# A change to a kernel

A Trainium2 kernel in raw Bass. Each change is traced through the code before it is run; then its result is given, and at the end why.

## The inputs

From the reference program:

~~~python
kernel_name = 'mk_xattn_ffn_d1_seqx_r4_665f51'
~~~

The reference program's inputs, by name, type and shape:

~~~text
x: float32 [16, 256, 256]
ctx_1024: float32 [16, 256, 256]
L0_xattn_Wq: float32 [256, 256]
L0_xattn_bq: float32 [256]
L0_xattn_Wk: float32 [256, 256]
L0_xattn_bk: float32 [256]
L0_xattn_Wv: float32 [256, 256]
L0_xattn_bv: float32 [256]
L0_ffn_Wg: float32 [256, 8]
L0_ffn_W1: float32 [8, 256, 1024]
L0_ffn_b1: float32 [8, 1024]
L0_ffn_W2: float32 [8, 1024, 256]
L0_ffn_b2: float32 [8, 256]
~~~

## The kernel

This version passes the check below. Parts that the changes do not touch are left out, as marked.

~~~python
import math
from contextlib import ExitStack
import numpy as np
import concourse.bass as bass
from concourse import mybir
F32 = mybir.dt.float32
F16 = mybir.dt.float16
BF16 = mybir.dt.bfloat16
I32 = mybir.dt.int32
ALU = mybir.AluOpType
ACT = mybir.ActivationFunctionType
AX = mybir.AxisListType
P = 128
def build(nc, x_d, ctx_d, wq_d, bq_d, wk_d, bk_d, wv_d, bv_d, wg_d, w1_d, b1_d, w2_d, b2_d, out_d):
    B, S, D = x_d.shape
    E, _, FF = w1_d.shape
    N = B * S
    K = max(N * 2 // E, 1)
    NT = N // P
    TP = 4
    NP = NT // TP
    PAIR = TP * P
    DC = D // P
    FC = FF // P
    KT = K // P
    SC = S // P
    EPS = 1e-5
    XS = 4.0
    AS = 16.0
    QS = XS * AS
    PS = 4096.0
    LIFT = PS * QS
    FS = 256.0
    SCORE = 1.0 / (XS * QS * math.sqrt(D))
    HI_ROUNDS, LO_ROUNDS = 8, 7
    LO_BITS = 2 * LO_ROUNDS
    STEP = [float(4 ** (HI_ROUNDS - 1 - r)) for r in range(HI_ROUNDS)] + [4.0 ** -(r + 1) for r in range(LO_ROUNDS)]
    ROUNDS = len(STEP)
    HOTS = 4
    KEEP = 5
    EARLY = 4
    ST_X1 = 4
    NOWHERE = float(N)
    LAST = B * S // P // 4 - 2
    with ExitStack() as stack:
        def sb(name, shape, dt=F32):
            return stack.enter_context(nc.sbuf_tensor(name, shape, dt))
        def sem(name):
            return stack.enter_context(nc.semaphore(name))
        rows_d = nc.dram_tensor("rows_d", [N, D + E], F32).ap()
# ... lines 51 to 54 left out
        onesf = sb("onesf", [P, P])
        pick = sb("pick", [P, E])
        order16 = sb("order16", [P, 4, P], BF16)
        iota16 = sb("iota16", [P, P, NT], BF16)
        iota8 = sb("iota8", [P, NT, KT])
        tileno = sb("tileno", [P, NT, KT])
        partno = sb("partno", [P, 1])
        mhalf = sb("mhalf", [P, TP])
        eps = sb("eps", [P, TP])
        act_tick = sb("act_tick", [P, 1]); dve_tick = sb("dve_tick", [P, 4]); pool_tick = sb("pool_tick", [P, KT + 1])
        w_hi = sb("w_hi", [P, DC, D], F16)
        w_lo = sb("w_lo", [P, DC, D], F16)
        wg = sb("wg", [P, DC, E])
        wgc = sb("wgc", [P, DC, E])
# ... lines 69 to 81 left out
        xn = sb("xn", [P, TP, D])
        xn2 = sb("xn2", [P, 2, TP, D])
        xrow = sb("xrow", [P, TP, 2, D], F16)
        st1 = sb("st1", [P, 2, 6]); st2 = sb("st2", [P, 2, 6]); st2L = sb("st2L", [P, 2, 2, 6])
        rstd1 = sb("rstd1", [P, TP]); nmr1 = sb("nmr1", [P, TP])
        rstd2 = sb("rstd2", [P, TP]); rstd2L = sb("rstd2L", [P, 2, TP]); nmr2L = sb("nmr2L", [P, 2, TP])
        xT = [sb(f"xT{i}", [P, DC, PAIR], F16) for i in "hl"]
        cT = [sb(f"cT{i}", [P, DC, PAIR], F16) for i in "hl"]
        gT = [sb(f"gT{i}", [P, DC, PAIR], F16) for i in "hl"]
# ... lines 91 to 95 left out
        logit = sb("logit", [P, NT, E])
        gate = sb("gate", [P, NT, E])
        HT = NT // 2
# ... lines 99 to 116 left out
        place = sb("place", [P, 2, NT, E])
        pos = sb("pos", [P, NT, E], I32)
        loi = sb("loi", [P, NT, E], I32); hii = sb("hii", [P, NT, E], I32)
        lo_e = sb("lo_e", [P, NT], BF16)
        hi_e = sb("hi_e", [P, NT])
        oneh = sb("oneh", [P, P, NT], BF16)
        inhi = sb("inhi", [P, NT, KT])
        val = sb("val", [P, NT, 2, KT], BF16)
        idp = sb("idp", [P, 2, KT])
# ... lines 126 to 149 left out
        bank = [stack.enter_context(nc.psum_tensor(f"bank{i}", [P, 2, 512], F32)) for i in range(4)]
        A_, B_, C_, D_ = bank
        rowT16 = [a.bitcast(F16)[:, 0:4 * P] for a in (C_[:, 0, :], C_[:, 1, :], D_[:, 1, :], C_[:, 0, :])]
        names = """ld_x0 ld_x1 ld_wqk ld_wv ld_wg ld_b ld_bv ld_b2 ld_c0 ld_c1 const0 const1 const2 const3 and_s same_s
            w_hi_s w_lo_s b_tr b_col wqk_tr wq_sum_s bq_s wq_off_s wqc_s wqc_hi wqc_lo wk_hi wk_lo
            m_mm m_hi m_lo u_mm ub_s wgc_s
            ln1_st ln1_var ln1_rstd ln1_mr ln1_nmr xn_rdy xbv wg_hi_s wg_lo_s
            x_tr x_hi x_lo c_tr c_hi c_lo g_mm g_hi g_lo v_mm v_hi v_lo
            s_mm s_max s_nb s_exp s_ri p_tr p_hi p_lo o_mm o_ev
            ln2_st ln2_var ln2_rstd late_st late_var late_rstd ln2_nmr xn2_pool xn2_rdy row_hi row_lo row_t st_x1 st_xn
            x2_tr x2_ev l_mm l_ev
            gate_r st_gate key_tr key_ev srch_c kint_s khi_s klo_s krel_s thr_s thr3_s srch_cmp srch_act srch_mm t12i_s tshl_s kth_s half_s
            kq_s kq_mm above_s tot_s pref_mm pos_a pos_s split_i early_s
# ... lines 163 to 167 left out
        def phase_a(body):
            for n in range(NP + 2):
                body(n, n)
        def runs(n, k, shift):
            return 0 <= k - shift < NP
        LD_X, LD_C = (s["ld_x0"], s["ld_x1"]), (s["ld_c0"], s["ld_c1"])
        def landed(n):
            return 16 * (n // 2 + 1)
        def half(a, h):
            return a[:, :, h * 2 * P:(h + 1) * 2 * P]
        def by_half(b, h):
            return b[:, h, :].rearrange("p (c k) -> p c k", c=2)
        def tiles(n):
            return bass.ds(n * TP, TP)
# ... lines 182 to 195 left out
            def body(n, k):
                if n + 2 < NP:
                    sp.wait_ge(s["c_tr"], n + 1)
                    sp.dma_start(ctx[:, n % 2], cv[:, tiles(n + 2), :]).then_inc(LD_C[n % 2], 16)
                    sp.wait_ge(s["ln1_st"], 2 * (n + 1))
                    sp.dma_start(xres[:, tiles(n + 2), :], xv[:, tiles(n + 2), :]).then_inc(LD_X[n % 2], 16)
                if k == 3:
                    sp.dma_start(w1r[:, :, :], w1_d[0].rearrange("(c p) f -> p c f", p=P)).then_inc(s["ld_w1"], 16)
                if k == NP - 2:
                    sp.dma_start(w2r[:, :, :], w2_d[0].rearrange("(c p) f -> p c f", p=P)).then_inc(s["ld_w2"], 16)
                if runs(n, k, 2):
                    sp.wait_ge(s["row_lo"], TP * (n - 1))
                    if n - 2 < LAST:
                        if n >= 3:
                            sp.wait_ge(s["l_mm"], n - 2)
                        for t in range(TP):
                            sp.dma_start_transpose(x2T[:, :, t * P:(t + 1) * P], xrow[:, t].rearrange("p a d -> p (a d)")).then_inc(s["row_t"], 16)
                    sp.dma_start(rv[:, tiles(n - 2), 0:D], xrow[:].rearrange("p t a d -> p t (a d)").bitcast(F32)).then_inc(s["st_xn"], 16)
# ... lines 214 to 230 left out
            def next_w1(e):
                sp.wait_ge(s["w1_lo_s"], 4 * e)
                sp.dma_start(w1r[:, :, :], w1_d[e].rearrange("(c p) f -> p c f", p=P)).then_inc(s["ld_w1"], 16)
# ... lines 234 to 246 left out
        def _(pool):
# ... lines 248 to 263 left out
            pool.iota(tileno[:], [[1, NT], [0, KT]], base=0, channel_multiplier=0,
                      allow_small_or_imprecise_dtypes=True).then_inc(s["const2"], 1)
            pool.iota(partno[:], [[0, 1]], base=0, channel_multiplier=1,
                      allow_small_or_imprecise_dtypes=True).then_inc(s["const2"], 1)
            pool.memset(lift[:], math.log(LIFT)).then_inc(s["const2"], 1)
            def pairs_of(a, h=None):
                v4 = a[:].rearrange("p (a b) -> p a b", a=2)
                return v4 if h is None else v4[:, h:h + 1]
            def ln1_scale(n):
                pool.wait_ge(s["ln1_st"], 2 * (n + 1))
                if n:
                    pool.wait_ge(s["xn_rdy"], TP * n)
                pool.tensor_scalar(pairs_of(rstd1), st1[:, :, 2:6:3], 1.0 / D, EPS, ALU.mult, ALU.add).then_inc(s["ln1_var"], 1)
                pool.wait_ge(s["ln1_var"], n + 1)
                pool.tensor_tensor(rstd1[:], rstd1[:], mhalf[:], ALU.pow).then_inc(s["ln1_rstd"], 1)
                pool.wait_ge(s["ln1_rstd"], n + 1)
                pool.tensor_tensor(pairs_of(nmr1), st1[:, :, 1:6:3], pairs_of(rstd1), ALU.mult).then_inc(s["ln1_mr"], 1)
                pool.wait_ge(s["ln1_mr"], n + 1)
                pool.tensor_scalar(nmr1[:], nmr1[:], -1.0, 1.0, ALU.mult, ALU.add).then_inc(s["ln1_nmr"], 1)
            def late_rstd(m):
                i = m - LAST
                pool.wait_ge(s["late_st"], 2 * (i + 1))
                pool.tensor_scalar(pairs_of(rstd2L[:, i]), st2L[:, i, :, 2:6:3], 1.0 / (D * XS * XS), EPS / (XS * XS), ALU.mult, ALU.add).then_inc(s["late_var"], 1)
                pool.wait_ge(s["late_var"], i + 1)
                pool.tensor_tensor(rstd2L[:, i], rstd2L[:, i], mhalf[:], ALU.pow).then_inc(s["late_rstd"], 1)
            def add_bv(n):
                pool.wait_ge(s["xn_rdy"], TP * (n + 1))
                pool.tensor_tensor(xres[:, tiles(n), :], xres[:, tiles(n), :], bv_bc[:].unsqueeze(1).broadcast_to([P, TP, D]), ALU.add).then_inc(s["xbv"], 1)
            def split_rows(m, meanwhile=None):
                if m >= 1:
                    pool.wait_ge(s["st_xn"], 16 * m)
                    pool.wait_ge(s["row_t"], 16 * TP * min(m, LAST))
                if m < LAST:
                    pool.tensor_copy(xrow[:, :, 0, :], xn2[:, m % 2]).then_inc(s["row_hi"], TP)
                else:
                    for t in range(TP):
                        pool.tensor_copy(xrow[:, t, 0, :], xn2[:, m % 2, t]).then_inc(s["row_hi"], 1)
                if meanwhile:
                    meanwhile(m + 1)
                pool.wait_ge(s["row_hi"], TP * (m + 1))
                if m < LAST:
                    pool.tensor_tensor(xrow[:, :, 1, :], xn2[:, m % 2], xrow[:, :, 0, :], ALU.subtract).then_inc(s["row_lo"], TP)
                else:
                    for t in range(TP):
                        pool.tensor_tensor(xrow[:, t, 1, :], xn2[:, m % 2, t], xrow[:, t, 0, :], ALU.subtract).then_inc(s["row_lo"], 1)
            def normed_rows(m):
                pool.wait_ge(s["ln2_st"], 2 * (m + 1))
                pool.tensor_scalar(pairs_of(rstd2), st2[:, :, 2:6:3], 1.0 / (D * XS * XS), EPS / (XS * XS), ALU.mult, ALU.add).then_inc(s["ln2_var"], 1)
                pool.wait_ge(s["ln2_var"], m + 1)
                pool.tensor_tensor(rstd2[:], rstd2[:], mhalf[:], ALU.pow).then_inc(s["ln2_rstd"], 1)
                pool.wait_ge(s["ln2_rstd"], m + 1)
                for t in range(TP):
                    pool.tensor_scalar(xn2[:, m % 2, t], xres[:, m * TP + t], st2[:, t // 2, 1 + 3 * (t % 2):2 + 3 * (t % 2)], rstd2[:, t:t + 1],
                                       ALU.subtract, ALU.mult).then_inc(s["xn2_pool"], 1)
                pool.wait_ge(s["xn2_pool"], TP * (m + 1))
                split_rows(m)
            pool.wait_ge(s["const1"], 5)
            ln1_scale(0)
            pool.iota(iota16[:], [[1, P], [0, NT]], base=0, channel_multiplier=0,
                      allow_small_or_imprecise_dtypes=True).then_inc(s["const3"], 1)
            ln1_scale(1)
            pool.wait_ge(s["ld_bv"], 16)
            add_bv(0)
            pool.tensor_copy(ident16[:], ident[:]).then_inc(s["ident16_s"], 1)
# ... lines 328 to 332 left out
            pool.memset(gain[:, 0:HI_ROUNDS + 2:HI_ROUNDS + 1, 3:4], 0.0)
            pool.memset(c128[:], 128.0).then_inc(s["srch_c"], 1)
            def body(n, k):
                if runs(n, k, -1) and k != 0:
                    ln1_scale(n + 1)
                if runs(n, k, 2) and n - 2 < LAST:
                    normed_rows(n - 2)
                if runs(n, k, -1):
                    add_bv(n + 1)
                if n == NP:
                    late_rstd(LAST)
                    pool.wait_ge(s["xn2_rdy"], TP)
                    split_rows(LAST, late_rstd)
                if n == NP + 1:
                    pool.wait_ge(s["xn2_rdy"], 2 * TP)
                    split_rows(LAST + 1)
# ... lines 349 to 387 left out
        def _(act):
            def hi(dst, src, mm, done, count, scale=1.0, bias=0.0, func=ACT.Identity):
                act.wait_ge(s[mm], count)
                act.activation(dst, src, func, bias=bias, scale=scale).then_inc(s[done], 1)
# ... lines 392 to 404 left out
            def x1_evict(m):
                for h in range(2):
                    act.wait_ge(s["x2_tr"], 2 * (m - LAST) + h + 1)
                    act.activation(half(x1T[m - LAST], h), by_half(C_, h), ACT.Copy).then_inc(s["x2_ev"], 1)
            def evict_v(n):
                if n < NP - 1:
                    act.wait_ge(s["v_mm"], n + 1)
                    act.activation(v[0][:, n % 2], D_[:].rearrange("p a (b d) -> p (a b) d", d=D), ACT.Identity).then_inc(s["v_hi"], 1)
                else:
                    for h in range(2):
                        act.wait_ge(s["v_mm"], n + 1 + h)
                        act.activation(v[0][:, n % 2, 2 * h:2 * h + 2], D_[:, h, :].rearrange("p (b d) -> p b d", d=D), ACT.Identity).then_inc(s["v_hi"], 1)
            def w1_hi(e, c):
                act.activation(w1[0][:, c], w1r[:, c], ACT.Copy, scale=FS).then_inc(s["w1_hi_s"], 1)
# ... lines 419 to 431 left out
            evict_v(0)
            def body(n, k):
                if runs(n, k, 0):
                    hi(xT[0][:], C_[:], "x_tr", "x_hi", n + 1, scale=XS)
                    if k == 0:
                        act.wait_ge(s["ub_s"], 1)
                    for c in range(DC):
                        act.wait_ge(s["g_mm"], DC * n + c + 1)
                        act.activation(gT[0][:, c, :], A_[:, c, :], ACT.Identity, bias=ub[:, c:c + 1]).then_inc(s["g_hi"], 1)
                if k == 0:
                    act.wait_ge(s["ld_wg"], 16)
                    act.activation(wg16[:, :, 0:E], wg[:], ACT.Copy, scale=AS).then_inc(s["wg_hi_s"], 1)
                    act.wait_ge(s["const2"], 5)
                if n == NP - 1:
                    evict_v(n)
                if runs(n, k, 1):
                    for h in range(2):
                        hi(half(pT[0], h), by_half(B_, h), "p_tr", "p_hi", 2 * (n - 1) + h + 1, scale=PS / LIFT)
                if runs(n, k, -1):
                    apply_ln1(n + 1)
                if runs(n, k, 0) and 0 < n < NP - 1:
                    evict_v(n)
                if runs(n, k, -1):
                    hi(cT[0][:], B_[:], "c_tr", "c_hi", n + 2, scale=XS)
                if n in (NP - 3, NP - 2):
                    act.wait_ge(s["ld_w1"], 16)
                    w1_hi(0, n - (NP - 3))
                if k >= NP:
                    x1_evict(n - 2)
                    if n == NP:
                        act.activation(act_tick[:], eps[:, 0:1], ACT.Sigmoid)
                    apply_ln2(n - 2)
                if runs(n, k, 0):
                    if k != 0:
                        act.wait_ge(s["p_tr"], 2 * n)
                        act.wait_ge(s["s_ri"], n)
                    for h in range(2):
                        act.wait_ge(s["s_max"], 2 * n + h + 1)
                        act.activation(nbias[:, 2 * h:2 * h + 2], nmax[:, 2 * h:2 * h + 2], ACT.Identity, bias=lift[:], scale=SCORE).then_inc(s["s_nb"], 1)
                        act.wait_ge(s["s_nb"], 2 * n + h + 1)
                        for t in range(2 * h, 2 * h + 2):
                            act.activation(prob[:, t, :], D_[:, t // 2, (t % 2) * S:(t % 2 + 1) * S], ACT.Exp,
                                           bias=nbias[:, t:t + 1], scale=SCORE,
                                           accum_out=rsum[:, t:t + 1]).then_inc(s["s_exp"], 1)
# ... lines 476 to 538 left out
        def _(dve):
            def stats(n, st, a, h):
                dve.bn_stats(st[:, h, :], xres[:, n * TP + 2 * h:n * TP + 2 * h + 2, :].rearrange("p t d -> p d t")).then_inc(s[a + "_st"], 1)
            def lo(dst, src, hi_, ready, count, done, scale=None):
                dve.wait_ge(s[ready], count)
                if scale is None:
                    dve.tensor_tensor(dst, src, hi_, ALU.subtract).then_inc(s[done], 1)
                else:
                    dve.scalar_tensor_tensor(dst, src, scale, hi_, ALU.mult, ALU.subtract).then_inc(s[done], 1)
# ... lines 548 to 559 left out
                dve.tensor_tensor(order16[:, 0], same16[:], before16[:], ALU.mult).then_inc(s["early_s"], 1)
                dve.tensor_copy(order16[:, 1:4], same16[:, :].unsqueeze(1).broadcast_to([P, 3, P])).then_inc(s["early_s"], 1)
# ... lines 562 to 580 left out
            lo(cT[1][:], C_[:], cT[0][:], "c_hi", 1, "c_lo", XS)
            lo(m_w[1][:].rearrange("p c d -> p (c d)"), A_[:, 0, :], m_w[0][:].rearrange("p c d -> p (c d)"), "m_hi", 1, "m_lo", 1.0 / AS)
            def small_results():
                dve.wait_ge(s["u_mm"], 2)
                dve.tensor_scalar(ub[:], A_[:, 1, P:P + DC], XS, None, ALU.mult).then_inc(s["ub_s"], 1)
                dve.scalar_tensor_tensor(wgc[:], A_[:, 1, 2 * P:2 * P + E].unsqueeze(1).broadcast_to([P, DC, E]), -1.0 / D, wg[:],
                                         ALU.mult, ALU.add).then_inc(s["wgc_s"], 1)
                dve.wait_ge(s["ub_s"], 1)
            def body(n, k):
                def next_stats():
                    dve.wait_ge(s["ln1_nmr"], n + 1)
                    dve.wait_ge(LD_X[(n + 1) % 2], landed(n + 1))
                    for h in range(2):
                        stats(n + 1, st1, "ln1", h)
                def low_v():
                    if n < NP - 1:
                        lo(v[1][:, n % 2], D_[:].rearrange("p a (b d) -> p (a b) d", d=D), v[0][:, n % 2], "v_hi", n + 1, "v_lo")
                    else:
                        for h in range(2):
                            lo(v[1][:, n % 2, 2 * h:2 * h + 2], D_[:, h, :].rearrange("p (b d) -> p b d", d=D),
                               v[0][:, n % 2, 2 * h:2 * h + 2], "v_hi", n + 1 + h, "v_lo")
                def x1_stats(h):
                    m = n - 1
                    if m < LAST:
                        if h == 0 and n >= 2:
                            dve.wait_ge(s["xn2_pool"], TP * (n - 1))
                        st, name = st2, "ln2_st"
                    else:
                        st, name = st2L[:, m - LAST], "late_st"
                    dve.wait_ge(s["o_ev"], TP * m + 2 * h + 2)
                    dve.bn_stats(st[:, h, :], xres[:, m * TP + 2 * h:m * TP + 2 * h + 2, :].rearrange("p t d -> p d t")).then_inc(s[name], 1)
# ... lines 612 to 616 left out
                    dve.scalar_tensor_tensor(n2, st2L[:, i, :, 1:6:3], -1.0, r2, ALU.mult, ALU.mult).then_inc(s["ln2_nmr"], 1)
# ... lines 618 to 623 left out
                def add_attended(t):
                    if t % 2 == 0:
                        dve.wait_ge(s["o_mm"], TP * (n - 1) + t + 2)
                    xt = xres[:, (n - 1) * TP + t]
                    dve.scalar_tensor_tensor(xt, A_[:, t // 2, (t % 2) * D:(t % 2 + 1) * D], rinv[:, t:t + 1], xt,
                                             ALU.mult, ALU.add).then_inc(s["o_ev"], 1)
                def row_max():
                    for h in range(2):
                        dve.wait_ge(s["s_mm"], 2 * n + h + 1)
                        if n:
                            dve.wait_ge(s["s_nb"], 2 * n)
                        dve.tensor_reduce(nmax[:, 2 * h:2 * h + 2], D_[:, h, :].rearrange("p (b k) -> p b k", k=S), AX.X, ALU.max, negate=True).then_inc(s["s_max"], 1)
# ... lines 636 to 638 left out
                    small_results()
                    low_v()
                if runs(n, k, 0):
                    lo(xT[1][:], C_[:], xT[0][:], "x_hi", n + 1, "x_lo", XS)
                    for c in range(DC):
                        dve.wait_ge(s["g_hi"], DC * n + c + 1)
                        dve.scalar_tensor_tensor(gT[1][:, c, :], A_[:, c, :], ub[:, c:c + 1], gT[0][:, c, :],
                                                 ALU.add, ALU.subtract).then_inc(s["g_lo"], 1)
                if n == NP - 1:
                    low_v()
# ... lines 649 to 653 left out
                    dve.wait_ge(s["s_ri"], n)
                if runs(n, k, 0) and 0 < n < NP - 1:
                    low_v()
                if 0 <= n - 3 < LAST:
                    src = D_ if n == NP else C_
                    dve.wait_ge(s["l_mm"], n - 2)
                    dve.tensor_reduce(logit[:, tiles(n - 3), :], src[:, 0, 0:2 * TP * E].rearrange("p (t a e) -> p t e a", a=2, e=E),
                                      AX.X, ALU.add).then_inc(s["l_ev"], 1)
                if n == NP - 1:
                    row_max()
                if n == NP:
                    late_scale(LAST)
                if runs(n, k, 1):
                    dve.wait_ge(s["xbv"], n)
                    for t in range(TP):
                        add_attended(t)
                if runs(n, k, -1):
                    lo(cT[1][:], B_[:], cT[0][:], "c_hi", n + 2, "c_lo", XS)
                if runs(n, k, 0) and n < NP - 1:
                    row_max()
                if runs(n, k, 1):
                    for h in range(2):
                        x1_stats(h)
                if k == 0:
# ... lines 678 to 755 left out
            def places(e, first):
                if not first:
                    dve.wait_ge(s["id_mm"], e)
                dve.tensor_copy(lo_e[:], loi[:, :, bass.ds(e, 1)].rearrange("p t o -> p (t o)")).then_inc(s["lo_s"], 1)
                dve.tensor_copy(hi_e[:], hii[:, :, bass.ds(e, 1)].rearrange("p t o -> p (t o)")).then_inc(s["hie_s"], 1)
                dve.wait_ge(s["hie_s"], e + 1)
                dve.tensor_tensor(inhi[:], iota8[:], hi_e[:, :].unsqueeze(2).broadcast_to([P, NT, KT]), ALU.is_equal).then_inc(s["hi_s"], 1)
                dve.wait_ge(s["hi_s"], e + 1)
                dve.tensor_tensor(val[:, :, 0, :], inhi[:], tileno[:], ALU.mult).then_inc(s["val_s"], 1)
                dve.tensor_scalar(val[:, :, 1, :], inhi[:], partno[:, 0:1], None, ALU.mult).then_inc(s["val_s"], 1)
                dve.wait_ge(s["lo_s"], e + 1)
            def onehot(j):
                part = slice(NT // HOTS * j, NT // HOTS * (j + 1))
                dve.tensor_tensor(oneh[:, :, part], iota16[:, :, part], lo_e[:, part].unsqueeze(1).broadcast_to([P, P, NT // HOTS]),
                                  ALU.is_equal).then_inc(s["hot_s"], 1)
            def read_list(e, first, from_=D_):
                dve.wait_ge(s["id_mm"], e + 1)
                if not first:
                    dve.wait_ge(s["ids_s_"], e)
                dve.tensor_copy(idp[:], from_[:, 0, 0:2 * KT].rearrange("p (a t) -> p a t", a=2)).then_inc(s["id_ev"], 1)
# ... lines 776 to 793 left out
            def b1_of(e, first):
                if not first:
                    dve.wait_ge(s["h_hi"], 2 * FC * e)
                dve.tensor_copy(b1e[:], bcol[:, bass.ds(e * FC, FC)]).then_inc(s["b1e_s"], 1)
# ... lines 798 to 861 left out
        def _(pe):
# ... lines 863 to 872 left out
            def x_transposes(n):
                for h in range(2):
                    pe.wait_ge(s["xn_rdy"], TP * n + 2 * h + 2)
                    last = transposes(C_, xn, 2 * h, 2 * h + 2)
                last.then_inc(s["x_tr"], 1)
            def half_T(out, src, h):
                for t in range(2):
                    for c in range(2):
                        last = pe.transpose(out[:, h, (2 * c + t) * P:(2 * c + t + 1) * P],
                                            src[:, 2 * h + t, c * P:(c + 1) * P], ident[:])
                return last
            def keep_awake(out, moving, times):
                for _ in range(times):
                    pe.matmul(out, before16[:], moving, start=True, stop=True)
# ... lines 887 to 896 left out
            NR = NB1 + 2 * DC
# ... lines 898 to 908 left out
            def small_products():
                pe.wait_ge(s["b_col"], 1)
                for d in range(DC):
                    for e in range(DC):
                        last = pe.matmul(A_[:, 1, P + d:P + d + 1], wqc[:, e, d * P:(d + 1) * P], bcol[:, NB1 + DC + e:NB1 + DC + e + 1],
                                         start=e == 0, stop=e == DC - 1)
                last.then_inc(s["u_mm"], 1)
                pe.wait_ge(s["ld_wg"], 16)
                pe.wait_ge(s["const1"], 6)
                for d in range(DC):
                    last = pe.matmul(A_[:, 1, 2 * P:2 * P + E], onesf[:], wg[:, d, :], start=d == 0, stop=d == DC - 1)
                last.then_inc(s["u_mm"], 1)
            def project_g(n):
                pe.wait_ge(s["c_lo"], n + 1)
                if n == 0:
                    pe.wait_ge(s["m_lo"], 1)
                    pe.wait_ge(s["ub_s"], 1)
                    pe.wait_ge(s["wgc_s"], 1)
                if n >= 2:
                    pe.wait_ge(s["o_ev"], TP * (n - 1))
                for e in range(DC):
                    pairs(A_[:, e, :], lambda a, d: m_w[a][:, d, e * P:(e + 1) * P],
                          lambda b, d: cT[b][:, d, :], DC).then_inc(s["g_mm"], 1)
            def transpose_p(n):
                for h in range(2):
                    pe.wait_ge(s["s_exp"], TP * (n - 1) + 2 * h + 2)
                    half_T(B_, prob, h).then_inc(s["p_tr"], 1)
# ... lines 936 to 944 left out
            def router(m):
                pe.wait_ge(s["row_t"], 16 * TP * (m + 1))
                pe.wait_ge(s["wg_lo_s"], 1)
                to = C_
                if m + 3 < NP:
                    pe.wait_ge(s["x_lo"], m + 4)
                else:
                    pe.wait_ge(s["s_exp"], TP * NP)
                    to = D_
                for t in range(TP):
                    for c in range(2 * DC):
                        last = pe.matmul(to[:, 0, t * 2 * E:(t + 1) * 2 * E], x2T[:, c, t * P:(t + 1) * P], wg16[:, c % DC, :],
                                         start=c == 0, stop=c == 2 * DC - 1)
                last.then_inc(s["l_mm"], 1)
            def attend(n):
                pe.wait_ge(s["v_lo"], n if n < NP else n + 1)
                if n < NP:
                    pe.wait_ge(s["g_lo"], DC * (n + 1))
                for t in range(TP):
                    if t % 2 == 0:
                        pe.wait_ge(s["p_lo"], 2 * (n - 1) + t // 2 + 1)
                    pairs(A_[:, t // 2, (t % 2) * D:(t % 2 + 1) * D], lambda a, c: pT[a][:, c, t * P:(t + 1) * P],
                          lambda b, c: v[b][:, (n - 1) % 2, (t // SC) * SC + c, :], SC).then_inc(s["o_mm"], 1)
            def transpose_ctx(n):
                pe.wait_ge(LD_C[(n + 1) % 2], landed(n + 1))
                if n:
                    pe.wait_ge(s["p_lo"], 2 * n)
                transposes(B_, ctx[:, (n + 1) % 2], 0, TP).then_inc(s["c_tr"], 1)
            def score(n):
                pe.wait_ge(s["g_lo"], DC * (n + 1))
                pe.wait_ge(s["x_lo"], n + 1)
                for t in range(TP):
                    if t == 0 or n == NP - 1 and t == 2:
                        pe.wait_ge(s["v_lo"], n + 1 + t // 2)
                    b0 = (t // SC) * S
                    last = pairs(D_[:, t // 2, (t % 2) * S:(t % 2 + 1) * S], lambda a, e: xT[a][:, e, t * P:(t + 1) * P],
                                 lambda b, e: gT[b][:, e, b0:b0 + S], DC)
                    if t % 2 == 1:
                        last.then_inc(s["s_mm"], 1)
            def transpose_x(n):
                if n >= 3:
                    pe.wait_ge(s["l_ev"], n - 2)
                x_transposes(n + 1)
            def x1_transposes(m):
                pe.wait_ge(s["l_ev"] if m == LAST else s["x2_ev"], LAST - 1 if m == LAST else 2)
                for h in range(2):
                    pe.wait_ge(s["o_ev"], TP * m + 2 * h + 2)
                    half_T(C_, xres[:, m * TP:(m + 1) * TP], h).then_inc(s["x2_tr"], 1)
            def late_router(m, h):
                to = (D_[:, 1], B_[:, 0])[m - LAST]
                if m > LAST:
                    pe.wait_ge(s["p_lo"], 2 * NP)
                elif h == 0:
                    pe.wait_ge(s["s_exp"], TP * NP)
                pe.wait_ge(s["x2_ev"], 2 * (m - LAST) + h + 1)
                for t in range(2 * h, 2 * h + 2):
                    for d in range(DC):
                        last = pe.matmul(to[:, t * E:(t + 1) * E], x1T[m - LAST][:, d, t * P:(t + 1) * P], wgc[:, d, :],
                                         start=d == 0, stop=d == DC - 1)
                if h:
                    last.then_inc(s["l_mm"], 1)
            def body(n, k):
                if k == 0:
                    project_v(0)
                    small_products()
                    x_transposes(0)
                if runs(n, k, 0):
                    project_g(n)
                if runs(n, k, 1):
                    transpose_p(n)
                if runs(n, k, 0) and k != 0:
                    project_v(n)
                if n == NP:
                    x1_transposes(LAST)
                    late_router(LAST, 0)
                if 0 <= n - 3 < LAST:
                    router(n - 3)
                if n == NP - 1:
                    score(n)
                if runs(n, k, 1):
                    attend(n)
                if runs(n, k, -1):
                    transpose_ctx(n)
                if runs(n, k, 0) and n < NP - 1:
                    score(n)
                if runs(n, k, -1):
                    transpose_x(n)
                if n == NP:
                    x1_transposes(LAST + 1)
                    late_router(LAST + 1, 0)
                    late_router(LAST + 1, 1)
                    late_router(LAST, 1)
# ... lines 1037 to 1042 left out
            pe.wait_ge(s["half_s"], 1)
            pe.wait_ge(s["srch_c"], 1)
            pe.matmul(A_[:, 1, 3:4], same16[:], c128[:], start=True, stop=True, skip_group_check=True)
            for r in range(ROUNDS):
                if r:
                    pe.wait_ge(s["thr_s"], r)
                pe.matmul(A_[:, 1, 2:3], same16[:], c128[:], start=True, stop=False, skip_group_check=True)
                pe.wait_ge(s["srch_act"], r + 1)
                pe.matmul(A_[:, 1, 2:3], half16[:], cnt[:, 2:3], start=False, stop=False, skip_group_check=True)
                pe.wait_ge(s["srch_cmp"], 2 * (r + 1))
                pe.matmul(A_[:, 1, 0:2], same16[:], cnt[:, 0:2], start=False, stop=True, skip_group_check=True).then_inc(s["srch_mm"], 1)
            pe.wait_ge(s["kq_s"], 1)
            pe.wait_ge(s["key_ev"], 2)
            pe.matmul(A_[:, 0, 0:E], onesf[:], kth_q[:], start=True, stop=True).then_inc(s["kq_mm"], 1)
            pe.wait_ge(s["tot_s"], 4)
            pe.wait_ge(s["early_s"], 2)
            order = order16[:].rearrange("q a p -> q (a p)")
            for j in range(4):
                pe.matmul(B_[:, 0, j * P:], tot[:, j // 2, j % 2:j % 2 + 1].broadcast_to([P, P]), order[:, 0:(4 - j) * P],
                          start=j == 0, stop=False)
            pe.wait_ge(s["above_s"], 2)
            pe.matmul(B_[:, 0, :], before16[:], above[:].rearrange("p a t e -> p (a t e)"), start=False, stop=True).then_inc(s["pref_mm"], 1)
            def list_part(e, j):
                if j == 0:
                    pe.wait_ge(s["val_s"], 2 * (e + 1))
                pe.wait_ge(s["hot_s"], HOTS * e + j + 1)
                for t in range(NT // HOTS * j, NT // HOTS * (j + 1)):
                    last = pe.matmul(D_[:, 0, 0:2 * KT], oneh[:, :, t], val[:, t].rearrange("p a j -> p (a j)"),
                                     start=t == 0, stop=t == NT - 1)
                if j == HOTS - 1:
                    last.then_inc(s["id_mm"], 1)
            def list_of(e, first):
                if not first:
                    pe.wait_ge(s["id_ev"], e)
                for j in range(HOTS):
                    list_part(e, j)
            def row_transposes(t):
                pe.wait_ge(s[f"gat_{t}"], 16)
                if t == 3:
                    pe.wait_ge(s["ex0_act"], 1)
                for c in range(4):
                    last = pe.transpose(rowT16[t][:, c * P:(c + 1) * P], ex16[:, t, c * P:(c + 1) * P], ident16[:])
                last.then_inc(s["ex_tr"], 1)
            def early_unit(f, q):
                cols = slice(q * 256, (q + 1) * 256)
                return pairs(bank[f // 2][:, f % 2, cols], lambda a, c: w1[a][:, c, f * P:(f + 1) * P],
                             lambda b, c: exT[:, DC * b + c, cols], DC)
# ... lines 1090 to 1110 left out
                if next2:
                    list_of(e + 2, False)
            list_of(0, True)
            keep_awake(C_[:, 1, 0:2 * P], iota16[:].rearrange("p a t -> p (a t)")[:, 0:2 * P], 16)
            pe.wait_ge(s["id_ev"], 1)
            pe.wait_ge(s["ident16_s"], 1)
            list_part(1, 0)
            list_part(1, 1)
            row_transposes(0)
            list_part(1, 2)
            row_transposes(1)
            list_part(1, 3)
            pe.wait_ge(s["w1_lo_s"], 4)
            pe.wait_ge(s["ex0_act"], 1)
# ... lines 1125 to 1138 left out
INS = ["x", "ctx_1024", "L0_xattn_Wq", "L0_xattn_bq", "L0_xattn_Wk", "L0_xattn_bk", "L0_xattn_Wv", "L0_xattn_bv",
       "L0_ffn_Wg", "L0_ffn_W1", "L0_ffn_b1", "L0_ffn_W2", "L0_ffn_b2"]
def kernel(**inputs):
# ... lines 1142 to 1145 left out
    for name in INS:
        a = np.ascontiguousarray(inputs[name])
        arrays[f"in_{name}"] = a
        args.append(nc.dram_tensor(f"in_{name}", a.shape, mybir.dt.from_np(a.dtype), kind="ExternalInput").ap())
    out = nc.dram_tensor("out", inputs["x"].shape, F32, kind="ExternalOutput").ap()
# ... lines 1151 to 1154 left out
~~~

## The check

Each version is built for the chip and then run in the instruction-level simulator with its race detector on. The run must end, and the outputs must be finite and agree with the reference within bounds. A version can fail by a data race, a semaphore race, a deadlock, NaN or inf, wrong values, a read of memory that it has not written, or a refusal by the build. The simulator fills memory that was never written with NaN and refuses most reads of bytes that still belong to an earlier tile.

## Change 1, to the kernel above

~~~diff
--- before.py
+++ after.py
@@ -55,11 +55,11 @@
         onesf = sb("onesf", [P, P])
         pick = sb("pick", [P, E])
         order16 = sb("order16", [P, 4, P], BF16)
-        iota16 = sb("iota16", [P, P, NT], BF16)
+        iota16 = sb("iota16", [P, P], BF16)
         iota8 = sb("iota8", [P, NT, KT])
         tileno = sb("tileno", [P, NT, KT])
         partno = sb("partno", [P, 1])
-        mhalf = sb("mhalf", [P, TP])
+        mhalf = sb("mhalf", [P, 2, TP])
         eps = sb("eps", [P, TP])
         act_tick = sb("act_tick", [P, 1]); dve_tick = sb("dve_tick", [P, 4]); pool_tick = sb("pool_tick", [P, KT + 1])
         w_hi = sb("w_hi", [P, DC, D], F16)
@@ -82,9 +82,9 @@
         xn = sb("xn", [P, TP, D])
         xn2 = sb("xn2", [P, 2, TP, D])
         xrow = sb("xrow", [P, TP, 2, D], F16)
-        st1 = sb("st1", [P, 2, 6]); st2 = sb("st2", [P, 2, 6]); st2L = sb("st2L", [P, 2, 2, 6])
-        rstd1 = sb("rstd1", [P, TP]); nmr1 = sb("nmr1", [P, TP])
-        rstd2 = sb("rstd2", [P, TP]); rstd2L = sb("rstd2L", [P, 2, TP]); nmr2L = sb("nmr2L", [P, 2, TP])
+        st12 = sb("st12", [P, 2, 2, 6]); st1, st2 = st12[:, 0], st12[:, 1]; st2L = sb("st2L", [P, 2, 2, 6])
+        rstd12 = sb("rstd12", [P, 2, TP]); rstd1, rstd2 = rstd12[:, 0], rstd12[:, 1]; nmr1 = sb("nmr1", [P, TP])
+        rstd2L = sb("rstd2L", [P, 2, TP]); nmr2L = sb("nmr2L", [P, 2, TP])
         xT = [sb(f"xT{i}", [P, DC, PAIR], F16) for i in "hl"]
         cT = [sb(f"cT{i}", [P, DC, PAIR], F16) for i in "hl"]
         gT = [sb(f"gT{i}", [P, DC, PAIR], F16) for i in "hl"]
@@ -117,9 +117,9 @@
         place = sb("place", [P, 2, NT, E])
         pos = sb("pos", [P, NT, E], I32)
         loi = sb("loi", [P, NT, E], I32); hii = sb("hii", [P, NT, E], I32)
-        lo_e = sb("lo_e", [P, NT], BF16)
+        lo_e = sb("lo_e", [P, NT, 2], BF16)
         hi_e = sb("hi_e", [P, NT])
-        oneh = sb("oneh", [P, P, NT], BF16)
+        oneh = sb("oneh", [P, NT, P], BF16)
         inhi = sb("inhi", [P, NT, KT])
         val = sb("val", [P, NT, 2, KT], BF16)
         idp = sb("idp", [P, 2, KT])
@@ -153,10 +153,10 @@
         names = """ld_x0 ld_x1 ld_wqk ld_wv ld_wg ld_b ld_bv ld_b2 ld_c0 ld_c1 const0 const1 const2 const3 and_s same_s
             w_hi_s w_lo_s b_tr b_col wqk_tr wq_sum_s bq_s wq_off_s wqc_s wqc_hi wqc_lo wk_hi wk_lo
             m_mm m_hi m_lo u_mm ub_s wgc_s
-            ln1_st ln1_var ln1_rstd ln1_mr ln1_nmr xn_rdy xbv wg_hi_s wg_lo_s
+            ln1_st var_s rstd_s ln1_mr ln1_nmr xn_rdy xbv wg_hi_s wg_lo_s
             x_tr x_hi x_lo c_tr c_hi c_lo g_mm g_hi g_lo v_mm v_hi v_lo
             s_mm s_max s_nb s_exp s_ri p_tr p_hi p_lo o_mm o_ev
-            ln2_st ln2_var ln2_rstd late_st late_var late_rstd ln2_nmr xn2_pool xn2_rdy row_hi row_lo row_t st_x1 st_xn
+            ln2_st late_st late_var late_rstd ln2_nmr xn2_pool xn2_rdy row_hi row_lo row_t st_x1 st_xn
             x2_tr x2_ev l_mm l_ev
             gate_r st_gate key_tr key_ev srch_c kint_s khi_s klo_s krel_s thr_s thr3_s srch_cmp srch_act srch_mm t12i_s tshl_s kth_s half_s
             kq_s kq_mm above_s tot_s pref_mm pos_a pos_s split_i early_s
@@ -269,23 +269,30 @@
             def pairs_of(a, h=None):
                 v4 = a[:].rearrange("p (a b) -> p a b", a=2)
                 return v4 if h is None else v4[:, h:h + 1]
-            def ln1_scale(n):
-                pool.wait_ge(s["ln1_st"], 2 * (n + 1))
-                if n:
-                    pool.wait_ge(s["xn_rdy"], TP * n)
-                pool.tensor_scalar(pairs_of(rstd1), st1[:, :, 2:6:3], 1.0 / D, EPS, ALU.mult, ALU.add).then_inc(s["ln1_var"], 1)
-                pool.wait_ge(s["ln1_var"], n + 1)
-                pool.tensor_tensor(rstd1[:], rstd1[:], mhalf[:], ALU.pow).then_inc(s["ln1_rstd"], 1)
-                pool.wait_ge(s["ln1_rstd"], n + 1)
-                pool.tensor_tensor(pairs_of(nmr1), st1[:, :, 1:6:3], pairs_of(rstd1), ALU.mult).then_inc(s["ln1_mr"], 1)
-                pool.wait_ge(s["ln1_mr"], n + 1)
-                pool.tensor_scalar(nmr1[:], nmr1[:], -1.0, 1.0, ALU.mult, ALU.add).then_inc(s["ln1_nmr"], 1)
+            def scales(i, first, second):
+                if first:
+                    pool.wait_ge(s["ln1_st"], 2 * (i + 1))
+                    if i:
+                        pool.wait_ge(s["xn_rdy"], TP * i)
+                if second:
+                    pool.wait_ge(s["ln2_st"], 2 * (i - 2))
+                which = slice(0 if first else 1, 2 if second else 1)
+                pool.tensor_scalar(rstd12[:, which].rearrange("p w (a b) -> p (w a) b", a=2),
+                                   st12[:, which].rearrange("p w a k -> p (w a) k")[:, :, 2:6:3],
+                                   1.0 / (D * XS * XS), EPS / (XS * XS), ALU.mult, ALU.add).then_inc(s["var_s"], 1)
+                pool.wait_ge(s["var_s"], i + 1)
+                pool.tensor_tensor(rstd12[:, which], rstd12[:, which], mhalf[:, which], ALU.pow).then_inc(s["rstd_s"], 1)
+                pool.wait_ge(s["rstd_s"], i + 1)
+                if first:
+                    pool.tensor_tensor(pairs_of(nmr1), st1[:, :, 1:6:3], rstd1.rearrange("p (a b) -> p a b", a=2), ALU.mult).then_inc(s["ln1_mr"], 1)
+                    pool.wait_ge(s["ln1_mr"], i + 1)
+                    pool.tensor_scalar(nmr1[:], nmr1[:], -1.0, XS, ALU.mult, ALU.add).then_inc(s["ln1_nmr"], 1)
             def late_rstd(m):
                 i = m - LAST
                 pool.wait_ge(s["late_st"], 2 * (i + 1))
                 pool.tensor_scalar(pairs_of(rstd2L[:, i]), st2L[:, i, :, 2:6:3], 1.0 / (D * XS * XS), EPS / (XS * XS), ALU.mult, ALU.add).then_inc(s["late_var"], 1)
                 pool.wait_ge(s["late_var"], i + 1)
-                pool.tensor_tensor(rstd2L[:, i], rstd2L[:, i], mhalf[:], ALU.pow).then_inc(s["late_rstd"], 1)
+                pool.tensor_tensor(rstd2L[:, i], rstd2L[:, i], mhalf[:, 0], ALU.pow).then_inc(s["late_rstd"], 1)
             def add_bv(n):
                 pool.wait_ge(s["xn_rdy"], TP * (n + 1))
                 pool.tensor_tensor(xres[:, tiles(n), :], xres[:, tiles(n), :], bv_bc[:].unsqueeze(1).broadcast_to([P, TP, D]), ALU.add).then_inc(s["xbv"], 1)
@@ -307,21 +314,16 @@
                     for t in range(TP):
                         pool.tensor_tensor(xrow[:, t, 1, :], xn2[:, m % 2, t], xrow[:, t, 0, :], ALU.subtract).then_inc(s["row_lo"], 1)
             def normed_rows(m):
-                pool.wait_ge(s["ln2_st"], 2 * (m + 1))
-                pool.tensor_scalar(pairs_of(rstd2), st2[:, :, 2:6:3], 1.0 / (D * XS * XS), EPS / (XS * XS), ALU.mult, ALU.add).then_inc(s["ln2_var"], 1)
-                pool.wait_ge(s["ln2_var"], m + 1)
-                pool.tensor_tensor(rstd2[:], rstd2[:], mhalf[:], ALU.pow).then_inc(s["ln2_rstd"], 1)
-                pool.wait_ge(s["ln2_rstd"], m + 1)
                 for t in range(TP):
                     pool.tensor_scalar(xn2[:, m % 2, t], xres[:, m * TP + t], st2[:, t // 2, 1 + 3 * (t % 2):2 + 3 * (t % 2)], rstd2[:, t:t + 1],
                                        ALU.subtract, ALU.mult).then_inc(s["xn2_pool"], 1)
                 pool.wait_ge(s["xn2_pool"], TP * (m + 1))
                 split_rows(m)
             pool.wait_ge(s["const1"], 5)
-            ln1_scale(0)
-            pool.iota(iota16[:], [[1, P], [0, NT]], base=0, channel_multiplier=0,
+            scales(0, True, False)
+            pool.iota(iota16[:], [[1, P]], base=0, channel_multiplier=0,
                       allow_small_or_imprecise_dtypes=True).then_inc(s["const3"], 1)
-            ln1_scale(1)
+            scales(1, True, False)
             pool.wait_ge(s["ld_bv"], 16)
             add_bv(0)
             pool.tensor_copy(ident16[:], ident[:]).then_inc(s["ident16_s"], 1)
@@ -333,8 +335,8 @@
             pool.memset(gain[:, 0:HI_ROUNDS + 2:HI_ROUNDS + 1, 3:4], 0.0)
             pool.memset(c128[:], 128.0).then_inc(s["srch_c"], 1)
             def body(n, k):
-                if runs(n, k, -1) and k != 0:
-                    ln1_scale(n + 1)
+                if 1 <= n < NP:
+                    scales(n + 1, n + 1 < NP, n >= 2)
                 if runs(n, k, 2) and n - 2 < LAST:
                     normed_rows(n - 2)
                 if runs(n, k, -1):
@@ -432,7 +434,7 @@
             evict_v(0)
             def body(n, k):
                 if runs(n, k, 0):
-                    hi(xT[0][:], C_[:], "x_tr", "x_hi", n + 1, scale=XS)
+                    hi(xT[0][:], C_[:], "x_tr", "x_hi", n + 1)
                     if k == 0:
                         act.wait_ge(s["ub_s"], 1)
                     for c in range(DC):
@@ -581,10 +583,8 @@
             lo(cT[1][:], C_[:], cT[0][:], "c_hi", 1, "c_lo", XS)
             lo(m_w[1][:].rearrange("p c d -> p (c d)"), A_[:, 0, :], m_w[0][:].rearrange("p c d -> p (c d)"), "m_hi", 1, "m_lo", 1.0 / AS)
             def small_results():
-                dve.wait_ge(s["u_mm"], 2)
+                dve.wait_ge(s["u_mm"], 1)
                 dve.tensor_scalar(ub[:], A_[:, 1, P:P + DC], XS, None, ALU.mult).then_inc(s["ub_s"], 1)
-                dve.scalar_tensor_tensor(wgc[:], A_[:, 1, 2 * P:2 * P + E].unsqueeze(1).broadcast_to([P, DC, E]), -1.0 / D, wg[:],
-                                         ALU.mult, ALU.add).then_inc(s["wgc_s"], 1)
                 dve.wait_ge(s["ub_s"], 1)
             def body(n, k):
                 def next_stats():
@@ -639,7 +639,7 @@
                     small_results()
                     low_v()
                 if runs(n, k, 0):
-                    lo(xT[1][:], C_[:], xT[0][:], "x_hi", n + 1, "x_lo", XS)
+                    lo(xT[1][:], C_[:], xT[0][:], "x_hi", n + 1, "x_lo")
                     for c in range(DC):
                         dve.wait_ge(s["g_hi"], DC * n + c + 1)
                         dve.scalar_tensor_tensor(gT[1][:, c, :], A_[:, c, :], ub[:, c:c + 1], gT[0][:, c, :],
@@ -654,11 +654,6 @@
                     dve.wait_ge(s["s_ri"], n)
                 if runs(n, k, 0) and 0 < n < NP - 1:
                     low_v()
-                if 0 <= n - 3 < LAST:
-                    src = D_ if n == NP else C_
-                    dve.wait_ge(s["l_mm"], n - 2)
-                    dve.tensor_reduce(logit[:, tiles(n - 3), :], src[:, 0, 0:2 * TP * E].rearrange("p (t a e) -> p t e a", a=2, e=E),
-                                      AX.X, ALU.add).then_inc(s["l_ev"], 1)
                 if n == NP - 1:
                     row_max()
                 if n == NP:
@@ -669,9 +664,21 @@
                         add_attended(t)
                 if runs(n, k, -1):
                     lo(cT[1][:], B_[:], cT[0][:], "c_hi", n + 2, "c_lo", XS)
+                if n == NP:
+                    for h in range(2):
+                        x1_stats(h)
+                if 0 <= n - 3 < LAST:
+                    src = D_ if n == NP else C_
+                    dve.wait_ge(s["l_mm"], n - 2)
+                    dve.tensor_reduce(logit[:, tiles(n - 3), :], src[:, 0, 0:2 * TP * E].rearrange("p (t a e) -> p t e a", a=2, e=E),
+                                      AX.X, ALU.add).then_inc(s["l_ev"], 1)
+                if n == NP - 1:
+                    dve.wait_ge(s["u_mm"], 2)
+                    dve.scalar_tensor_tensor(wgc[:], C_[:, 1, 0:E].unsqueeze(1).broadcast_to([P, DC, E]), -1.0 / D, wg[:],
+                                             ALU.mult, ALU.add).then_inc(s["wgc_s"], 1)
                 if runs(n, k, 0) and n < NP - 1:
                     row_max()
-                if runs(n, k, 1):
+                if runs(n, k, 1) and n < NP:
                     for h in range(2):
                         x1_stats(h)
                 if k == 0:
@@ -756,7 +763,7 @@
             def places(e, first):
                 if not first:
                     dve.wait_ge(s["id_mm"], e)
-                dve.tensor_copy(lo_e[:], loi[:, :, bass.ds(e, 1)].rearrange("p t o -> p (t o)")).then_inc(s["lo_s"], 1)
+                dve.tensor_copy(lo_e[:], loi[:, :, bass.ds(e, 1)].broadcast_to([P, NT, 2])).then_inc(s["lo_s"], 1)
                 dve.tensor_copy(hi_e[:], hii[:, :, bass.ds(e, 1)].rearrange("p t o -> p (t o)")).then_inc(s["hie_s"], 1)
                 dve.wait_ge(s["hie_s"], e + 1)
                 dve.tensor_tensor(inhi[:], iota8[:], hi_e[:, :].unsqueeze(2).broadcast_to([P, NT, KT]), ALU.is_equal).then_inc(s["hi_s"], 1)
@@ -766,7 +773,9 @@
                 dve.wait_ge(s["lo_s"], e + 1)
             def onehot(j):
                 part = slice(NT // HOTS * j, NT // HOTS * (j + 1))
-                dve.tensor_tensor(oneh[:, :, part], iota16[:, :, part], lo_e[:, part].unsqueeze(1).broadcast_to([P, P, NT // HOTS]),
+                dve.tensor_tensor(oneh[:, part].rearrange("p t (k o) -> p t k o", o=2),
+                                  iota16[:].rearrange("p (k o) -> p k o", o=2).unsqueeze(1).broadcast_to([P, NT // HOTS, P // 2, 2]),
+                                  lo_e[:, part].unsqueeze(2).broadcast_to([P, NT // HOTS, P // 2, 2]),
                                   ALU.is_equal).then_inc(s["hot_s"], 1)
             def read_list(e, first, from_=D_):
                 dve.wait_ge(s["id_mm"], e + 1)
@@ -913,17 +922,11 @@
                         last = pe.matmul(A_[:, 1, P + d:P + d + 1], wqc[:, e, d * P:(d + 1) * P], bcol[:, NB1 + DC + e:NB1 + DC + e + 1],
                                          start=e == 0, stop=e == DC - 1)
                 last.then_inc(s["u_mm"], 1)
-                pe.wait_ge(s["ld_wg"], 16)
-                pe.wait_ge(s["const1"], 6)
-                for d in range(DC):
-                    last = pe.matmul(A_[:, 1, 2 * P:2 * P + E], onesf[:], wg[:, d, :], start=d == 0, stop=d == DC - 1)
-                last.then_inc(s["u_mm"], 1)
             def project_g(n):
                 pe.wait_ge(s["c_lo"], n + 1)
                 if n == 0:
                     pe.wait_ge(s["m_lo"], 1)
                     pe.wait_ge(s["ub_s"], 1)
-                    pe.wait_ge(s["wgc_s"], 1)
                 if n >= 2:
                     pe.wait_ge(s["o_ev"], TP * (n - 1))
                 for e in range(DC):
@@ -986,10 +989,20 @@
                     pe.wait_ge(s["l_ev"], n - 2)
                 x_transposes(n + 1)
             def x1_transposes(m):
-                pe.wait_ge(s["l_ev"] if m == LAST else s["x2_ev"], LAST - 1 if m == LAST else 2)
+                if m == LAST:
+                    pe.wait_ge(s["l_ev"], LAST - 1)
+                    pe.wait_ge(s["wgc_s"], 1)
+                else:
+                    pe.wait_ge(s["x2_ev"], 2)
                 for h in range(2):
                     pe.wait_ge(s["o_ev"], TP * m + 2 * h + 2)
                     half_T(C_, xres[:, m * TP:(m + 1) * TP], h).then_inc(s["x2_tr"], 1)
+            def router_sums():
+                pe.wait_ge(s["ld_wg"], 16)
+                pe.wait_ge(s["const1"], 6)
+                for d in range(DC):
+                    last = pe.matmul(C_[:, 1, 0:E], onesf[:], wg[:, d, :], start=d == 0, stop=d == DC - 1)
+                last.then_inc(s["u_mm"], 1)
             def late_router(m, h):
                 to = (D_[:, 1], B_[:, 0])[m - LAST]
                 if m > LAST:
@@ -1017,14 +1030,16 @@
                 if n == NP:
                     x1_transposes(LAST)
                     late_router(LAST, 0)
-                if 0 <= n - 3 < LAST:
-                    router(n - 3)
                 if n == NP - 1:
                     score(n)
                 if runs(n, k, 1):
                     attend(n)
                 if runs(n, k, -1):
                     transpose_ctx(n)
+                if 0 <= n - 3 < LAST:
+                    router(n - 3)
+                if n == NP - 1:
+                    router_sums()
                 if runs(n, k, 0) and n < NP - 1:
                     score(n)
                 if runs(n, k, -1):
@@ -1043,6 +1058,8 @@
             pe.wait_ge(s["half_s"], 1)
             pe.wait_ge(s["srch_c"], 1)
             pe.matmul(A_[:, 1, 3:4], same16[:], c128[:], start=True, stop=True, skip_group_check=True)
+            pe.wait_ge(s["early_s"], 2)
+            order = order16[:].rearrange("q a p -> q (a p)")
             for r in range(ROUNDS):
                 if r:
                     pe.wait_ge(s["thr_s"], r)
@@ -1051,12 +1068,12 @@
                 pe.matmul(A_[:, 1, 2:3], half16[:], cnt[:, 2:3], start=False, stop=False, skip_group_check=True)
                 pe.wait_ge(s["srch_cmp"], 2 * (r + 1))
                 pe.matmul(A_[:, 1, 0:2], same16[:], cnt[:, 0:2], start=False, stop=True, skip_group_check=True).then_inc(s["srch_mm"], 1)
+                if r >= ROUNDS - 5:
+                    keep_awake(D_[:, 0, 0:2 * P], order[:, 0:2 * P], 4)
             pe.wait_ge(s["kq_s"], 1)
             pe.wait_ge(s["key_ev"], 2)
             pe.matmul(A_[:, 0, 0:E], onesf[:], kth_q[:], start=True, stop=True).then_inc(s["kq_mm"], 1)
             pe.wait_ge(s["tot_s"], 4)
-            pe.wait_ge(s["early_s"], 2)
-            order = order16[:].rearrange("q a p -> q (a p)")
             for j in range(4):
                 pe.matmul(B_[:, 0, j * P:], tot[:, j // 2, j % 2:j % 2 + 1].broadcast_to([P, P]), order[:, 0:(4 - j) * P],
                           start=j == 0, stop=False)
@@ -1067,7 +1084,7 @@
                     pe.wait_ge(s["val_s"], 2 * (e + 1))
                 pe.wait_ge(s["hot_s"], HOTS * e + j + 1)
                 for t in range(NT // HOTS * j, NT // HOTS * (j + 1)):
-                    last = pe.matmul(D_[:, 0, 0:2 * KT], oneh[:, :, t], val[:, t].rearrange("p a j -> p (a j)"),
+                    last = pe.matmul(D_[:, 0, 0:2 * KT], oneh[:, t], val[:, t].rearrange("p a j -> p (a j)"),
                                      start=t == 0, stop=t == NT - 1)
                 if j == HOTS - 1:
                     last.then_inc(s["id_mm"], 1)
@@ -1111,14 +1128,14 @@
                 if next2:
                     list_of(e + 2, False)
             list_of(0, True)
-            keep_awake(C_[:, 1, 0:2 * P], iota16[:].rearrange("p a t -> p (a t)")[:, 0:2 * P], 16)
+            keep_awake(C_[:, 1, 0:2 * P], order16[:, 0:2].rearrange("p a k -> p (a k)"), 40)
             pe.wait_ge(s["id_ev"], 1)
             pe.wait_ge(s["ident16_s"], 1)
             list_part(1, 0)
             list_part(1, 1)
             row_transposes(0)
+            row_transposes(1)
             list_part(1, 2)
-            row_transposes(1)
             list_part(1, 3)
             pe.wait_ge(s["w1_lo_s"], 4)
             pe.wait_ge(s["ex0_act"], 1)
~~~

### Trace

**Step 1. Inventory, in diff order.**
- `iota16` becomes [P,P]; `mhalf` becomes [P,2,TP].
- `st1`,`st2` become views of `st12`; `rstd1`,`rstd2` become views of `rstd12`.
- `lo_e` becomes [P,NT,2]; `oneh` becomes [P,NT,P].
- `var_s`,`rstd_s` replace four semaphores.
- `scales` replaces `ln1_scale` and the head of `normed_rows`; LN1 now carries XS. `late_rstd` reads `mhalf[:, 0]`.
- Pool calls `scales(n+1, ...)` for 1 <= n < NP.
- Act `x_hi` and DVE `x_lo` lose their scale.
- `small_results` waits `u_mm` 1; `wgc` is made at n=NP-1 from `C_[:,1,0:E]`.
- DVE logit reduce moves behind `cT` lo; at n=NP `x1_stats` precedes it.
- `places`, `onehot`, `list_part` use the new layouts.
- PE: sums move to `router_sums`, `router` follows `transpose_ctx`, and `x1_transposes(LAST)` gains a `wgc_s` wait.
- PE: the `early_s` wait moves ahead of the search, `keep_awake` on `D_[:,0]` joins the last five rounds, the `C_[:,1]` filler uses `order16`, and `row_transposes(1)` moves.

**Step 2. Shapes in `scales`.** With `which=slice(0,2)`, `rstd12` [P,2,4] becomes [P,4,2], and strides 4 and 2 merge since 4 = 2*2. `st12` [P,2,2,6] becomes [P,4,6], and `2:6:3` selects 2 and 5, giving [P,4,2]. For one group both are [P,2,2]. `mhalf[:, which]` is [P,1 or 2,4], matching. All are SBUF operands, legal on Pool. The memset of `mhalf` is left out, so its whole-tensor coverage cannot be read.

**Step 3. Counts.** The calls are i=0, i=1, then n=1..NP-1 giving i=2..NP. Each increments `var_s` and `rstd_s` once and waits i+1. At n=2, i=3, the `ln2_st` wait is 2 (row group 0). At n=NP-1, i=NP, it is 2(NP-2), covering m up to NP-3 = LAST-1, and `first` is false. `normed_rows(n-2)` follows with exactly that group ready. `ln1_nmr` is incremented NP times, as before.

**Step 4. Can joining LN1 with LN2 close a cycle?** Pool body n now waits for stats of m=n-2 before LN1 of n+1. Those come from DVE body n-1, whose `x1_stats` waits `xn2_pool` TP*(n-2), from `normed_rows(n-3)` in Pool body n-1. That Pool body needed m=n-3, from DVE body n-2. The chain steps back to n=1, where `second` is false. The calls to `next_stats` are left out, but the old Pool body already put `ln1_scale(n+1)` before `normed_rows(n-2)`, so the same `ln1_st` demand preceded the same `xn2_pool` release.

**Step 5. Overwrites of the shared statistics.** DVE rewrites `st1` after `ln1_nmr` n+1, incremented after its reads. It rewrites `st2` after `dve.wait_ge(s["xn2_pool"], TP * (n - 1))`, and those increments follow the joint read. A first-only call does not touch the `st2` half. `rstd1` is rewritten after `xn_rdy` TP*i. `rstd2` is rewritten after Pool's own wait on `xn2_pool` inside `normed_rows`. Pool producer-to-reader pairs each have a semaphore wait, which the Trainium skill's GPSIMD page asks for only across cores.

**Step 6. Values.** (var/XS² + EPS/XS²)^-0.5 is XS*rstd. `nmr1` was 1 - mean*rstd and is now XS - XS*mean*rstd, so the affine result is XS times the old one. `x_hi` then uses scale 1 and `x_lo` is a plain subtraction with one PSUM input. The printed consumer of `xn` is `x_transposes`; `apply_ln1` is left out. `add_bv` works on `xres`, not on `xn`. The scale agrees.

**Step 7. `wgc` and the removed waits.** `small_results` reads only `A_[:,1,P:P+DC]`, covered by `u_mm` 1. `project_g(0)` keeps `ub_s`, so this read precedes the overwrite. `wg_hi` still waits `ld_wg`; its low half is in left-out lines. At n=NP-1 PE runs `router(NP-4)`, which waits `x_lo` NP, so Act and DVE are done with C_. `router_sums` then writes `C_[:,1]` while DVE may read `C_[:,0]`: different banks, and the Trainium skill's PSUM page makes collisions per bank and quadrant. DVE waits `u_mm` 2. `x1_transposes(LAST)` waits `wgc_s` 1 before touching C_, and `late_router` comes later on PE.

**Step 8. Moved router, middle trip n=4.** PE: attend, `transpose_ctx`, `router(1)` needing `row_t` 16*TP*2 (Pool body 3) and `x_lo` 5, then score, then `transpose_x` needing `l_ev` 2. DVE: `add_attended`, `cT` lo (needs `c_tr` 6, already issued before the router), reduce, then `row_max`. No producer sits behind its waiter. SP's transpose of m=2 waits `l_mm` 2, supplied by this router.

**Step 9. Last trips.** At NP-1 DVE does `row_max`, attended rows, reduce, `wgc`, stats; PE does score, attend, router, sums. The orders agree. At NP PE does `x1_transposes(LAST)` (needs `l_ev` NP-3, from DVE body NP-1), attend, then `router(NP-3)` into `D_[:,0]` after all `s_exp`. DVE issues `o_ev` and late stats before waiting `l_mm` NP-2. `l_mm` cannot be met by a late router, because PE issues both finishing halves afterwards. PE's `x1_transposes(LAST+1)` needs `o_ev` and `x2_ev`, both independent of the final reduce.

**Step 10. One-hot layout.** The output is [P,NT/4,64,2]. `iota16` gives steps 0,2,1 and `lo_e` steps 2,0,1: three free dims, fitting the three-dimensional patterns the Trainium skill's scalar-operand page names for this instruction. `iota16` at (k,o) is 2k+o, so `oneh[:, t]` holds the old column `oneh[:, :, t]`. `lo_e` is filled in both copies; `lo_s` is waited before `onehot`. Reuse of `oneh` is closed by `id_mm` e. The old flattened use of `iota16` is replaced by [P,256] from `order16`.

**Step 11. New fillers.** `order16` is ready after `early_s` 2. Does moving that wait earlier block the search? Its increments sit in a DVE helper whose call is left out; its inputs `same16` and `before16` are constants and no search result feeds it. `D_[:,0]` last held the router(NP-3) logits, which DVE consumed before search thresholds could exist; by the last five rounds PE has waited `thr_s` repeatedly. `search_round` is left out, so another reader of that bank cannot be excluded. `list_part` later writes the bank on the same PE queue. The counting group is in `A_[:,1]`, another bank.

**Step 12. `row_transposes(1)` earlier.** It needs `gat_1`, from list 0 (`id_ev` 1), not from `list_part(1,2)`. It writes `C_[:,1]` after the filler on PE, while list 1 accumulates in `D_[:,0]`. No conflict shows.

**Step 13. Weighing.** No fault follows from the printed lines. The riskiest new access is the search filler into `D_[:,0]`; `pe.wait_ge(s["thr_s"], r)` closes it behind the logit read. Next is `C_[:,1,0:E]`, closed by `x_lo` NP and `wgc_s`. The residual risk lies in left-out users and in the call site of the `early_s` helper. The forecast is a pass.

Verdict before the run: it passes the check (chance of passing: 82 in 100).

### Result

The version passed the check. It also gave the right result on a Trainium2 chip.

## Why change 1 passed

A near version failed with a data race:

~~~text
RaceCondition: Single-core race (core 0)
WRITE(oneh) without proper synchronization with prior op READ(oneh) which is PE instruction #1195, but this WRITE is only synchronized with PE instructions through #1163.
Prior Instruction I-3991 :  PE Matmult out=[dt.float32@bank2_set+512:[[1024, 128], [1, 256]]] in=[dt.bfloat16@oneh_set:[[4096, 128], [1, 256]], dt.bfloat16@before16_set:[[128, 128], [1, 128]]] start_tensor_calc=True stop_tensor_calc=True tile_size=(128, 128) tile_position=(0, 0) 
[cut]
~~~

From that version to this one:

~~~diff
--- before.py
+++ after.py
@@ -1129,5 +1129,5 @@
                     list_of(e + 2, False)
             list_of(0, True)
-            keep_awake(C_[:, 1, 0:2 * P], oneh[:, 0:2].rearrange("p a k -> p (a k)"), 40)
+            keep_awake(C_[:, 1, 0:2 * P], order16[:, 0:2].rearrange("p a k -> p (a k)"), 40)
             pe.wait_ge(s["id_ev"], 1)
             pe.wait_ge(s["ident16_s"], 1)
~~~

The easiest place to break is the operand of the warm-up matmuls between list 0 and list 1. `iota16` shrinks to [P, P], so its old 256-column read needs a new source. `keep_awake(C_[:, 1, 0:2 * P], order16[:, 0:2]..., 40)` supplies one.

The near version read `oneh[:, 0:2]` there. The message shows that read: output `bank2_set+512`, which is `C_[:, 1]`, and 256 columns of `oneh_set`. `places(e)` lets the vector engine past only `id_mm` e. That increment sits on the last matmul of a list, before the warm-up matmuls. `onehot` could therefore rewrite `oneh` while they still read it. The message puts the reader at PE #1195 and the write's synchronization at #1163. The writer is likely `onehot` for list 1, because PE issues `list_part(1, 0)` only after the warm-up.

`order16` has no such writer. Its two printed writes each increment `early_s`, PE waits `early_s` 2 before the search rounds, and no printed line writes it later. The other operand, `before16`, is the same in both versions. `oneh` is then read in printed lines only by list matmuls, which `id_mm` covers.

The deciding rule comes from the message: a write must be ordered after every prior read of the same bytes. The chip result was right for this version; the near version on a chip is not run.

The trace in hindsight. Step 10 comes nearest to the cause: it closes reuse of `oneh` with `id_mm` e, which holds because only list matmuls read it, and notes that `order16` replaces the flattened `iota16`. It never asks whether the warm-up read lies after `id_mm`, nor who rewrites its source. Step 11 supplies `early_s` 2, and step 13 ranks the write into `D_[:,0]` above this read. Recounted: `scales` makes NP+1 calls, the last `ln2_st` wait is 2(NP-2), and `l_ev` LAST-1 equals NP-3. The pass settles, in the simulator, the doubts on `mhalf` coverage, the `early_s` helper's call site and other users of `D_[:,0]`, which rested on left-out lines.

To carry over. When a warm-up matmul placed after a list's completion increment changes its source buffer, check that every earlier writer of that buffer is finished before it, and that any later writer waits, directly or through another engine, for an increment on the last warm-up matmul or on a PE matmul, transpose or explicit drain issued after it.
